# A change to a kernel

A Trainium2 kernel in raw Bass. Each change is traced through the code before it is run; then its result is given, and at the end why.

## The inputs

From the reference program:

~~~python
kernel_name = 'mk_prb_d1_jaxref_r4_a31bfd'
_drawn_inputs = setup_inputs
def setup_inputs(seed: int=0):
    np.random.seed(seed)
    _w = jnp.asarray
    def _L0_attn_setup():
        import jax, jax.numpy as jnp
        import numpy as np
        import math
        B, L, D_MODEL = (2, 512, 256)
        NUM_HEADS = 16
        FEATURE_DIM = 16
        HEAD_DIM = D_MODEL // NUM_HEADS
        EPS = 1e-12
        def taylor_exp(x):
            d = x.shape[-1]
            r2 = math.sqrt(2.0)
            rd = math.sqrt(d)
            rrd = math.sqrt(rd)
            x2 = (x[..., :, None] * x[..., None, :]).reshape(*x.shape[:-1], d * d) / r2
            ones = jnp.ones_like(x[..., :1])
            return jnp.concatenate([ones, x / rrd, x2 / rd], axis=-1)
        key = jax.random.key(seed)
        k0, k1, k2, k3, k4 = jax.random.split(key, 5)
        hidden_states = jax.random.normal(k0, (B, L, D_MODEL), dtype=jnp.float32)
        s = 1.0 / math.sqrt(D_MODEL)
        Wq = jax.random.normal(k1, (FEATURE_DIM * NUM_HEADS, D_MODEL), dtype=jnp.float32) * s
        Wk = jax.random.normal(k2, (FEATURE_DIM * NUM_HEADS, D_MODEL), dtype=jnp.float32) * s
        Wv = jax.random.normal(k3, (NUM_HEADS * HEAD_DIM, D_MODEL), dtype=jnp.float32) * s
        Wo = jax.random.normal(k4, (D_MODEL, NUM_HEADS * HEAD_DIM), dtype=jnp.float32) * s
        return {'hidden_states': hidden_states, 'Wq': Wq, 'Wk': Wk, 'Wv': Wv, 'Wo': Wo}
    _L0_attn_in = _L0_attn_setup()
    def _L0_ffn_setup():
        import jax, jax.numpy as jnp
        import numpy as np
        E = 8
        TOP_K = 2
        DIM = 256
        HID = 512
        key = jax.random.key(seed)
        k1, k2, k3, k4, k5 = jax.random.split(key, 5)
        s = 0.02
        x = jax.random.normal(k1, (2, 512, DIM), dtype=jnp.float32)
        Wg = jax.random.normal(k2, (DIM, E), dtype=jnp.float32) * s
        W1 = jax.random.normal(k3, (E, DIM, HID), dtype=jnp.float32) * s
        W2 = jax.random.normal(k4, (E, DIM, HID), dtype=jnp.float32) * s
        W3 = jax.random.normal(k5, (E, HID, DIM), dtype=jnp.float32) * s
        return {'x': x, 'Wg': Wg, 'W1': W1, 'W2': W2, 'W3': W3}
    _L0_ffn_in = _L0_ffn_setup()
    _d = {'L0_attn_hidden_states': _L0_attn_in['hidden_states'], 'L0_attn_Wq': _L0_attn_in['Wq'], 'L0_attn_Wk': _L0_attn_in['Wk'], 'L0_attn_Wv': _L0_attn_in['Wv'], 'L0_attn_Wo': _L0_attn_in['Wo'], 'L0_ffn_Wg': _L0_ffn_in['Wg'], 'L0_ffn_W1': _L0_ffn_in['W1'], 'L0_ffn_W2': _L0_ffn_in['W2'], 'L0_ffn_W3': _L0_ffn_in['W3']}
    _x0 = _d['L0_attn_hidden_states']
    _d['L0_attn_hidden_states'] = jax.random.normal(jax.random.fold_in(jax.random.key(seed), 1), (8, 512, 256), dtype=_x0.dtype)
    del _x0
    return _d
def setup_inputs(seed=0):
    import zlib
    import numpy as np
    out = dict(_drawn_inputs(seed))
    spreads = {}
    factors = {'L0_ffn_Wg': 3.884, 'L0_ffn_W1': 3.387, 'L0_ffn_W2': 3.356, 'L0_ffn_W3': 3.354}
    for name, (base, spread) in spreads.items():
        noise = np.random.default_rng([zlib.crc32(name.encode()), seed]).standard_normal(out[name].shape)
        drawn = base * np.exp(spread * noise) if base else spread * noise
        out[name] = jnp.asarray(drawn.astype(out[name].dtype))
    for name, factor in factors.items():
        out[name] = (out[name] * factor).astype(out[name].dtype)
    return out
~~~

## The kernel

This version passes the check below. Parts that the changes do not touch are left out, as marked.

~~~python
from contextlib import ExitStack
import concourse.bass as bass
from concourse import mybir
P = 128
NTOK = 4096
D = 256
NB = NTOK // P
NBATCH = 8
NE = 8
HID = 512
H = 16
NT = 2 * NB + NE - 1
NEG = -3.0e38
HA = 17
GR = 4
XW = D + NE + 8
VW = D + NE
PAIRS = 2 * NTOK // NBATCH
SPARE = 2 * NTOK
# ... lines 20 to 28 stand in the diff
I32 = mybir.dt.int32
U32 = mybir.dt.uint32
ALU = mybir.AluOpType
ACT = mybir.ActivationFunctionType
AX = mybir.AxisListType
# ... lines 34 to 36 left out
def slot_b(n):
    b, qd = divmod(n, 4)
    steps = [("T", b, 0)] if qd == 0 else []
    if n:
        steps.append(("t", (n - 1) // 4, (n - 1) % 4))
    if qd == 0:
        steps.append(("c", b, 2))
    elif qd == 1:
        steps += [("x", b + 1, 0), ("x", b + 1, 1)] if b < LAST else []
    elif qd == 2:
        steps += [("c", b + 1, 0)] if b < LAST else []
    else:
        steps.append(("y", b, 0))
        steps += [("c", b + 1, 1)] if b < LAST else []
    return steps
def slot_c(n):
    b, qd = divmod(n, 4)
    if qd == 0:
        return ([("y", b - 1, 1)] if b else []) + [("c", b, 3), ("r", b, 0)]
    if qd == 1:
        return ([("o", b - 1, 0)] if b else []) + ([("v", b + 1, 0), ("v", b + 1, 1)] if b < LAST else [])
    if qd == 2:
        return ([("v", b + 1, 2), ("v", b + 1, 3)] if b < LAST else []) + ([("o", b - 1, 1)] if b else [])
    return [("C", b + 1, 0)] if b < LAST else [("G", 0, 0)]
# ... lines 61 to 67 stand in the diff
    steps = list(FIRST)
    for n in range(NQ):
        steps += slot_a(n) + slot_b(n) + slot_c(n)
# ... lines 71 to 76 left out
def build(nc, x, wqk, wv, wo, w12, w3, out):
    with ExitStack() as ctx:
# ... lines 79 to 87 left out
            def take(self, name, words, dt=F32, shape=None):
                lo, self.at = self.at, self.at + -(-words // 8) * 8
                assert self.at <= self.hi, (name, self.at, self.hi)
                n = words * 2 if dt == BF16 else words
                t = nc.alloc_sbuf_tensor_at(name, [P, n], dt, offset=org + 4 * lo)[:, :]
                if shape is None:
                    return t
                dims = "abcdef"[:len(shape)]
                return t.rearrange(f"p ({' '.join(dims)}) -> p {' '.join(dims)}", **dict(zip(dims, shape)))
        keep = Region(0, 344)
        ident = keep.take("ident", P)
        glist = keep.take("glist", 72, I32)
        texp = keep.take("texp", 72, I32)
        km = keep.take("km", 2)
        pidx = keep.take("pidx", 2, I32)
        pf = keep.take("pf", 2)
        warm = keep.take("warm", 1)
        A0 = room - 49152
        B0, D0, E0 = A0 + 8192, A0 + 16384, A0 + 32768
        W3h = Region(A0, B0).take("w3h", 8192, F32R, (NE * 4, D))
        W3l = Region(B0, D0).take("w3l", 8192, F32R, (NE * 4, D))
        W3r = Region(B0, D0).take("w3r", 8192, F32, (NE * 4, D))
        W12h = Region(D0, E0).take("w12h", 16384, F32R, (NE * 4, HID))
        W12l = Region(E0, room).take("w12l", 16384, F32R, (NE * 4, HID))
        W12r = Region(E0, room).take("w12r", 16384, F32, (NE * 4, HID))
        banks = ctx.enter_context(nc.psum_tensor("banks", [P, 8, 512], F32))
# ... lines 114 to 121 left out
        rq = Region(344, A0)
        Ks = rq.take("Ks", 2048, F32, (2, 2, 512))
        below = rq.take("below", 128, F32, (4, 32))
        Cs = rq.take("Cs", 128, F32, (4, 32))
        CT = rq.take("CT", 16, F32, (4, 4))
# ... lines 127 to 132 stand in the diff
        cb = rq.take("cb", NE)
        off = rq.take("off", NE)
        sel = rq.take("sel", 64, F32, (NBATCH, NE))
        cumt = rq.take("cumt", NE)
        gapt = rq.take("gapt", NE)
        rown = rq.take("rown", P)
        lists = rq.take("lists", P)
# ... lines 140 to 153 left out
        rw = w3_lo(6, 8)
# ... lines 155 to 159 left out
        gt8 = rr.take("gt8", 64, F32, (NE, NE))
        step8 = rr.take("step8", 64, F32, (NBATCH, NE))
        iota = rr.take("iota", P)
        i128 = rr.take("i128", 32)
        ge8 = rr.take("ge8", 64, F32, (NE, NE))
# ... lines 165 to 168 left out
        i8m = rr.take("i8m", NE)
        tl = rr.take("tl", NE)
        end = rr.take("end", NE)
        of = rr.take("of", 4)
        ones = rw.take("ones", P)
# ... lines 174 to 180 stand in the diff
        wqk_r = rs.take("wqk_r", 1024, F32, (2, 512))
        wv_r = rs.take("wv_r", 2 * VW, F32, (2, VW))
        wo_r = rs.take("wo_r", 512, F32, (2, D))
        xa = [w12_lo(n).take(f"xa{i}", 1024, F32, (4, D)) for i, n in enumerate((8, 10, 13, 15))]
        r8 = Region(D0 + 8192, D0 + 11264)
        xb = [r8.take(f"xb{i}", 4 * XW, F32, (4, XW)) for i in range(2)]
        Wvh = r8.take("Wvh", 2 * VW, F32R, (2, VW))
        zero = r8.take("zero", XW)
        sm = r8.take("sm", 32, F32, (2, 4, 4))
        q9 = w12_lo(9)
        Wvl = q9.take("Wvl", 2 * VW, F32R, (2, VW))
        iota_i = q9.take("iota_i", P, I32)
        ids_i = q9.take("ids_i", 32, I32)
        st6 = q9.take("st6", 48, F32, (2, 4, 6))
        mv = q9.take("mv", 16, F32, (2, 4, 2))
        xTh = w12_hi(11).take("xTh", 1024, F32R, (2, 512))
        xTl = w12_lo(11).take("xTl", 1024, F32R, (2, 512))
        Wqh = w12_hi(12).take("Wqh", 1024, F32R, (2, 512))
# ... lines 199 to 203 left out
        Woh = r15.take("Woh", 512, F32R, (2, D))
        Wol = r15.take("Wol", 512, F32R, (2, D))
        i8 = iota[:, 0:NE]
        xs_d = nc.dram_tensor("xs_scr", (SPARE + P, XW), F32, kind="Internal").ap()
        xin = x.rearrange("(b i p) c -> b p i c", i=4, p=P)
        ores = out[0:NTOK, :].rearrange("(b i p) c -> b p i c", i=4, p=P)
        signals("c_ones", "c_id", "c_z", "c_cs0", "c_below", "c_one", "c_onesb", "c_trib", "c_iota", "c_ids", "c_p",
# ... lines 211 to 220 stand in the diff
            m, n = MISC[key]
            e.wait_ge(s[f"m{m}"], n)
# ... lines 223 to 226 left out
        def bb(ap, n=NB):
            return ap.unsqueeze(2).to_broadcast([P, n, NE])
        def be(ap, n=NB):
            return ap.unsqueeze(1).to_broadcast([P, n, NE])
        def unit(n):
            return slice(2 * n, 2 * n + 2)
        def rows(n):
            return slice(4 * n, 4 * n + 4)
        def x_landed(e, b):
            e.wait_ge(s[f"d_x{b % 4}"], 16 * (b // 4 + (b % 4 != 0)))
# ... lines 237 to 247 stand in the diff
                done(e, "o", b, h)
                e.dma_start(ores[b][:, 2 * h:2 * h + 2, :], xa[b % 4][:, 2 * h:2 * h + 2, :]).then_inc(s[f"d_o{b % 4}"], 16)
            def load_w12(n):
                e.dma_start(W12r[:, unit(n), :], w12[:, unit(n), :]).then_inc(s[f"d_w{n}"], 16)
            def load_w3(n):
                e.dma_start(W3r[:, rows(n), :], w3[:, rows(n), :]).then_inc(s[f"d_t{n}"], 16)
            for b in range(NBATCH):
                if b == 0:
                    e.wait_ge(s["v_wa"], 3)
                if b < 4:
                    load_w12(2 * b)
                if b == LAST:
                    e.wait_ge(s["p_qk"], 4 * NBATCH)
# ... lines 261 to 263 left out
                if b == LAST - 1:
                    e.wait_ge(s["p_v"], 4 * NBATCH)
# ... lines 266 to 291 left out
            e.wait_ge(s["p_t"], NQ)
# ... lines 293 to 295 left out
            e.wait_ge(s["v_te"], 1)
            load_w3(6)
            e.wait_ge(s["p_o"], 2 * NBATCH)
# ... lines 299 to 303 left out
        def gpsimd_program(e):
            e.memset(ones[:], 1.0).then_inc(s["c_ones"], 1)
            e.wait_ge(s["c_ones"], 1)
# ... lines 307 to 312 stand in the diff
            e.memset(below[:], 0.0).then_inc(s["c_below"], 1)
# ... lines 314 to 345 stand in the diff
                    e.wait_ge(s["p_gt"], t - GR + 1)
                e.indirect_dma_start(xg[:, t % GR, :], None, xs_d,
                                     bass.IndirectOffsetOnAxis(glist[:, t:t + 1].bitcast(U32), 0)).then_inc(s[f"d_g{t % GR}"], 16)
            def scatter(t):
# ... lines 350 to 353 left out
                    e.wait_ge(s["d_z"], 32)
                else:
# ... lines 356 to 365 stand in the diff
            e.wait_ge(s["d_xs1"], 512)
            e.wait_ge(s["d_z"], 32)
# ... lines 368 to 383 stand in the diff
                    if n >= 2 and h == 0:
                        e.wait_ge(s["p_av"], n - 1)
                    e.activation(T0[n % 2][:, 2 * h:2 * h + 2, :], banks[:, 2 * h:2 * h + 2, :], ACT.Square, scale=0.25,
# ... lines 387 to 394 left out
            def squares2(n):
                e.wait_ge(s["p_s"], 5 * n + 5)
                e.activation(T2[:], banks[:, 0:4, 0:256], ACT.Square, scale=0.25, bias=1.0).then_inc(s["a_s"], 1)
            def step(kind, b, k):
                if kind == "x":
                    e.wait_ge(s["p_x"], 2 * b + k + 1)
                    if b:
                        e.wait_ge(s["p_qk"], 4 * b)
                    e.activation(xTh[:, k, :], bank("x", b, k), ACT.Copy).then_inc(s["a_xh"], 1)
                elif kind == "c" and k % 2 == 0:
                    e.wait_ge(s["p_qk"], 4 * b + k + 1)
                    release(e.activation(Qs[k // 2][:], bank("c", b, k), ACT.Copy), "c", b, k)
                elif kind == "C":
                    e.wait_ge(s["p_c"], b + 1)
                    if b:
                        e.wait_ge(s["p_ct"], b)
                    else:
                        e.wait_ge(s["c_cs0"], 1)
                    release(e.activation(Cs[:, :, 0:HA], bank("C", b, 0)[:, 0:4 * HA].rearrange("p (r c) -> p r c", r=4),
                                         ACT.Copy), "C", b, 0)
                elif kind == "y":
                    e.wait_ge(s["p_y"], 2 * b + k + 1)
# ... lines 417 to 422 stand in the diff
            def w12_high(n):
                e.wait_ge(s[f"d_w{n}"], 16)
                e.activation(W12h[:, unit(n), :], W12r[:, unit(n), :], ACT.Copy).then_inc(s["a_wh"], 1)
# ... lines 426 to 437 stand in the diff
                b, qd = divmod(n, 4)
                squares0(n)
                for item in slot_a(n):
                    step(*item)
                if (b, qd) in W12_WITH:
                    u = W12_WITH[b, qd]
                    if u == 8:
                        e.wait_ge(s["p_x"], 2 * NBATCH - 2)
                        e.wait_ge(s["d_xs0"], 512)
                    elif u == 9:
# ... lines 448 to 459 stand in the diff
                e.wait_ge(s["p_gt"], t + 1)
                if t:
                    e.wait_ge(s["p_g"], t)
                e.activation(xgh[:], banks[:, 4, 0:256].rearrange("p (k n) -> p k n", k=2), ACT.Copy).then_inc(s["a_gt"], 1)
            def high_s(t):
# ... lines 465 to 467 left out
                e.activation(sTh[:], banks[:, 5, :], ACT.Copy).then_inc(s["a_st"], 1)
# ... lines 469 to 472 left out
            for t in range(NT + 1):
                if t >= 1:
                    high_s(t - 1)
                if t < NT:
                    e.wait_ge(s["p_h"], t + 1)
                    e.activation(hs[:], banks[:, 2 * (t % 2), :], ACT.Silu).then_inc(s["a_si"], 1)
                if t + 1 < NT:
                    expert_x(t + 1)
                if t + 1 < NE:
                    if t == 0:
                        e.wait_ge(s["p_av"], NQ)
                    w3_high(t + 1)
                if UNITS + t < 16:
                    if t == 2:
                        e.wait_ge(s["p_y"], 2 * NBATCH)
                    elif t == 3:
# ... lines 489 to 501 stand in the diff
                for t in range(4):
# ... lines 503 to 533 stand in the diff
            def w12_low(n):
                e.wait_ge(s["a_wh"], n + 1)
                e.tensor_tensor(W12l[:, unit(n), :], W12r[:, unit(n), :], W12h[:, unit(n), :].bitcast(F32),
                                ALU.subtract).then_inc(s["v_wl"], 1)
            def w3_low(n):
                e.wait_ge(s["a_th"], n + 1)
                e.tensor_tensor(W3l[:, rows(n), :], W3r[:, rows(n), :], W3h[:, rows(n), :].bitcast(F32),
                                ALU.subtract).then_inc(s["v_tl"], 1)
            def copy_yw(n):
# ... lines 543 to 546 left out
                e.tensor_tensor(yw[:, n % 2, :].rearrange("p (i m) -> p i m", i=4), banks[:, 4, :].rearrange("p (i m) -> p i m", i=4),
                                CT[:, n % 4, :].unsqueeze(2).to_broadcast([P, 4, P]), ALU.add).then_inc(s["v_yw"], 1)
            def normalise(b, qd):
# ... lines 550 to 553 left out
                e.tensor_scalar(rd[:, u], y4[:, :, :, 16], 2e-12, None, ALU.add).then_inc(s["v_rd"], 1)
# ... lines 555 to 557 left out
                if b:
                    e.wait_ge(s["p_y"], 2 * (b - 1) + qd // 2 + 1)
                i = e.tensor_tensor(yn[:, :, 64 * qd:64 * qd + 64].rearrange("p i (r c) -> p i r c", r=4), y4[:, :, :, 0:16],
                                    rd[:, u].unsqueeze(3).to_broadcast([P, 4, 4, 16]), ALU.mult)
                release(i, "t", b, qd)
            def step(kind, b, k):
                if kind == "x":
                    e.wait_ge(s["a_xh"], 2 * b + k + 1)
                    release(e.tensor_tensor(xTl[:, k, :], bank("x", b, k), xTh[:, k, :].bitcast(F32), ALU.subtract), "x", b, k)
                elif kind == "c" and k % 2:
                    e.wait_ge(s["p_qk"], 4 * b + k + 1)
                    if k == 1 and b:
                        e.wait_ge(s["p_s"], 5 * (4 * b - 2))
                    elif k == 3 and b:
                        e.wait_ge(s["p_s"], 5 * (4 * b))
                    e.wait_ge(s["c_km"], 1)
# ... lines 574 to 576 left out
                elif kind == "v":
                    e.wait_ge(s["p_v"], 4 * b + k + 1)
# ... lines 579 to 581 left out
                    e.tensor_copy(L[:, k, :], bank("v", b, k)[:, D:VW]).then_inc(s["v_rt"], 1)
# ... lines 583 to 595 left out
                elif kind == "G":
                    e.wait_ge(s["p_gl"], 1)
# ... lines 598 to 601 left out
                elif kind == "o":
                    e.wait_ge(s["p_o"], 2 * b + k + 1)
                    xr = xa[b % 4][:, 2 * k:2 * k + 2, :]
# ... lines 605 to 610 stand in the diff
                then(e.tensor_reduce(ix[:], eq[:], AX.X, ALU.min))
# ... lines 612 to 618 stand in the diff
                then(e.tensor_tensor(gx[:, 0, :], m12[:, 1], m12[:, 0], ALU.subtract), "v_d")
            def gates(b):
                w = xb[b % 2][:, :, D:D + NE]
                e.wait_ge(s["a_ex"], b + 1)
                then(e.tensor_scalar(gx[:, 1, :], gx[:, 0, :], 1.0, None, ALU.add))
                then(e.reciprocal(gx[:, 1, :], gx[:, 1, :]))
                then(e.tensor_tensor(gx[:, 2, :], gx[:, 0, :], gx[:, 1, :], ALU.mult))
                then(e.tensor_tensor(w, oh[:, 0], bb(gx[:, 1, :], 4), ALU.mult))
                then(e.tensor_tensor(eq[:], oh[:, 1], bb(gx[:, 2, :], 4), ALU.mult))
                then(e.tensor_tensor(w, w, eq[:], ALU.add), "v_cw")
            def places(b):
                o = bank("r", b, 0)
                e.wait_ge(s["p_rk"], b + 1)
# ... lines 632 to 641 left out
                then(e.tensor_scalar(slots[:, :, 4 * b:4 * b + 4], sf[:], float(PAIRS * b), None, ALU.add), "v_slots")
            def tiles():
                then(e.tensor_tensor(c32[:], cum[:, NBATCH, :].unsqueeze(2).to_broadcast([P, NE, 32]),
                                     i128[:].unsqueeze(1).to_broadcast([P, NE, 32]), ALU.is_gt))
                then(e.tensor_reduce(tl[:], c32[:], AX.X, ALU.add))
                then(e.tensor_scalar(tl[:], tl[:], 1.0, None, ALU.max))
# ... lines 648 to 654 stand in the diff
                then(e.tensor_scalar(rk[:, 1, :], i8, of[:, 0:1], None, ALU.is_equal))
                then(e.tensor_tensor(rk[:, 2, :], rk[:, 1, :], tl[:], ALU.mult))
# ... lines 657 to 674 stand in the diff
                then(e.tensor_tensor(cmp[:], iota[:, 0:72].unsqueeze(2).to_broadcast([P, 72, 7]),
                                     end[:, 0:7].unsqueeze(1).to_broadcast([P, 72, 7]), ALU.is_ge))
# ... lines 677 to 744 stand in the diff
                e.wait_ge(s["a_gt"], t + 1)
                e.tensor_tensor(xgl[:], banks[:, 4, 0:256].rearrange("p (k n) -> p k n", k=2), xgh[:].bitcast(F32),
                                ALU.subtract).then_inc(s["v_gt"], 1)
            def low_s(t):
                e.wait_ge(s["a_st"], t + 1)
                e.tensor_tensor(sTl[:], banks[:, 5, :], sTh[:].bitcast(F32), ALU.subtract).then_inc(s["v_st"], 1)
            def weigh_y(t):
# ... lines 752 to 755 left out
                e.tensor_scalar(yo[:, t % 2, :], banks[:, 6 + t % 2, 0:256], xg[:, t % GR, bass.ds(expert + D, 1)], None,
                                ALU.mult).then_inc(s["v_yo"], 1)
# ... lines 758 to 778 left out
        def tensor_program(e):
            def scores(n, part):
                b, qd = divmod(n, 4)
# ... lines 782 to 798 left out
            def attend(n):
                b, qd = divmod(n, 4)
# ... lines 801 to 814 left out
            def step(kind, b, k):
# ... lines 816 to 832 stand in the diff
                elif kind == "v":
                    for j in range(2):
                        done(e, "x", b, j)
                    e.wait_ge(s["v_wa"], 2)
# ... lines 837 to 840 left out
                    i.then_inc(s["p_v"], 1)
# ... lines 842 to 866 left out
                elif kind == "o":
                    for j in range(2):
                        done(e, "y", b, j)
                    e.wait_ge(s["v_wa"], 3)
# ... lines 871 to 876 left out
                elif kind == "r":
                    e.wait_ge(s["v_M"], b + 1)
# ... lines 879 to 883 left out
                    i.then_inc(s["p_rk"], 1)
                elif kind == "G":
                    e.wait_ge(s["v_li"], 1)
                    e.transpose(o[:, 0:P], lists[:], ident[:]).then_inc(s["p_gl"], 1)
            def free(key):
# ... lines 889 to 894 stand in the diff
                scores(n, 0)
# ... lines 896 to 907 left out
            def transpose_g(t):
                e.wait_ge(s[f"d_g{t % GR}"], 16 * (t // GR + 1))
                if t:
                    e.wait_ge(s["v_gt"], t)
# ... lines 912 to 980 left out
def kernel(L0_attn_hidden_states, L0_attn_Wq, L0_attn_Wk, L0_attn_Wv, L0_attn_Wo,
# ... lines 982 to 990 left out
    wq, wk, wv, wo = (np.asarray(w).T for w in (L0_attn_Wq, L0_attn_Wk, L0_attn_Wv, L0_attn_Wo))
    wqk = np.stack([stacked(wq), stacked(wk)], axis=2).reshape(D, 512)
# ... lines 993 to 1009 left out
~~~

## The check

Each version is built for the chip and then run in the instruction-level simulator with its race detector on. The run must end, and the outputs must be finite and agree with the reference within bounds. A version can fail by a data race, a semaphore race, a deadlock, NaN or inf, wrong values, a read of memory that it has not written, or a refusal by the build. The simulator fills memory that was never written with NaN and refuses most reads of bytes that still belong to an earlier tile.

## Change 1, to the kernel above

~~~diff
--- before.py
+++ after.py
@@ -20,9 +20,11 @@
 LAST = NBATCH - 1
 NQ = 4 * NBATCH
 UNITS = 10
-W12_BY_POOL = (12, 14)
+WARM = 20
+W12_BY_POOL = (0, 1, 2, 3, 4, 5, 6, 7, 12, 14)
 W12_WITH = {(1, 0): 0, (1, 2): 1, (2, 0): 2, (2, 2): 3, (3, 0): 4, (3, 2): 5, (4, 0): 6, (4, 2): 7, (6, 3): 8,
             (7, 3): 9}
+W12_POOL_WITH = {(1, 0): 0, (1, 3): 1, (2, 0): 2, (2, 3): 3, (3, 0): 4, (3, 3): 5, (4, 0): 6, (4, 3): 7}
 F32 = mybir.dt.float32
 BF16 = mybir.dt.bfloat16
 F32R = mybir.dt.float32r
@@ -61,7 +63,7 @@
 def sends_with(n):
     b, qd = divmod(n, 4)
     return (b, 4 * qd - 4, 4 * qd) if qd in (1, 2) else None
-FIRST = (("x", 0, 0), ("x", 0, 1), ("c", 0, 0), ("c", 0, 1))
+FIRST = (("x", 0, 0), ("x", 0, 1), ("c", 0, 1), ("c", 0, 0))
 END = (("t", LAST, 3), ("y", LAST, 1), ("o", LAST, 0), ("o", LAST, 1))
 def misc_uses():
     table, used = {}, [0, 0, 0]
@@ -127,6 +129,7 @@
         rd = rq.take("rd", 32, F32, (2, 4, 4))
         slots = rq.take("slots", 64, I32, (2, NB))
         cmp = rq.take("cmp", 72 * 7, F32, (72, 7))
+        part = rq.take("part", P)
         tf = rq.take("tf", 72)
         cum = rq.take("cum", 72, F32, (NE + 1, NE))
         gap = rq.take("gap", 64, F32, (NBATCH, NE))
@@ -174,7 +177,6 @@
         trib = rw.take("trib", P // 2, BF16)
         onesb = rw.take("onesb", P // 2, BF16)
         Mb = rw.take("Mb", 16, BF16)
-        part = rw.take("part", P)
         dummy = rw.take("dummy", P)
         sf = rr.take("sf", 8, F32, (2, 4))
         rs = Region(D0, D0 + 8192)
@@ -211,10 +213,10 @@
                 "c_km", "c_b4", "d_z", "d_wqk", "d_wv", "d_wo", *(f"d_xc{i}" for i in range(4)),
                 *(f"d_x{i}" for i in range(4)), "d_xs0", "d_xs1", *(f"d_o{i}" for i in range(4)),
                 *(f"d_w{i}" for i in range(16)), *(f"d_t{i}" for i in range(NE)),
-                "v_bn", "v_ag", "v_nt", "v_id", "c_pad", "v_xn", "p_x", "a_xh", "a_wa", "v_wa", "p_qk", "p_v",
+                "v_bn", "v_ag", "v_ve", "a_ln", "a_rt", "v_nt", "g_id", "c_const", "v_xn", "p_x", "a_xh", "a_wa", "v_wa", "p_qk", "p_v",
                 "p_s", "a_s", "g_mk", "p_av", "v_yw", "p_c", "p_ct", "p_t", "v_rd", "v_yn", "p_y", "a_yt", "p_o",
                 "m0", "m1", "m2", "a_wh", "v_wl", "g_wl", "a_th", "v_tl",
-                "v_rt", "v_M", "p_rk", "v_d", "a_ex", "v_slots", "v_te", "v_cw", "v_spare", "v_li", "p_gl", *(f"d_g{i}" for i in range(GR)), "p_gt", "a_gt", "v_gt", "p_h", "p_g",
+                "v_rt", "v_M", "p_rk", "v_d", "a_ex", "v_slots", "v_te", "v_cw", "v_li", "p_gl", *(f"d_g{i}" for i in range(GR)), "p_gt", "a_gt", "v_gt", "p_h", "p_g",
                 "a_si", "v_mu", "p_st", "a_st", "v_st", "p_yo", "v_yo", "d_sc")
         MISC, USED = misc_uses()
         def done(e, *key):
@@ -237,11 +239,14 @@
         def out_sent(e, b):
             e.wait_ge(s[f"d_o{b % 4}"], 32 * (b // 4 + 1))
         def sync_program(e):
-            for i in range(4):
+            for i in (0, 2):
                 e.dma_start(xa[0][:, i, :], xin[0][:, i, :]).then_inc(s[f"d_xc{i}"], 16)
-            for b in range(1, 4):
+            e.dma_start(wqk_r[:], wqk).then_inc(s["d_wqk"], 16)
+            e.dma_start(xa[1][:], xin[1]).then_inc(s["d_x1"], 16)
+            e.dma_start(wo_r[:], wo).then_inc(s["d_wo"], 16)
+            for b in (2, 3):
                 e.dma_start(xa[b][:], xin[b]).then_inc(s[f"d_x{b}"], 16)
-            e.wait_ge(s["v_spare"], 1)
+            e.wait_ge(s["c_z"], 2)
             e.dma_start(xs_d[SPARE:SPARE + P, :], zero[:]).then_inc(s["d_z"], 16)
             e.dma_start(out[NTOK:NTOK + P, :], zero[:, 0:D]).then_inc(s["d_z"], 16)
             def store_out(b, h):
@@ -307,6 +312,11 @@
             e.affine_select(out=ident[:], in_=ones[:], pattern=[[-1, P]], compare_op=ALU.is_equal, fill=0.0,
                             base=0, channel_multiplier=1).then_inc(s["c_id"], 1)
             e.iota(pidx[:, 0:1], pattern=[[0, 1]], base=0, channel_multiplier=1).then_inc(s["c_p"], 1)
+            e.iota(iota_i[:], pattern=[[1, P]], base=0, channel_multiplier=0).then_inc(s["c_iota"], 1)
+            e.iota(ids_i[:], pattern=[[P, NB]], base=0, channel_multiplier=1).then_inc(s["c_ids"], 1)
+            e.memset(onesb[:], 1.0).then_inc(s["c_onesb"], 1)
+            e.affine_select(out=trib[:], in_=ones[:], pattern=[[1, P]], compare_op=ALU.is_gt, fill=0.0,
+                            base=0, channel_multiplier=-1).then_inc(s["c_trib"], 1)
             for u in range(2):
                 e.memset(vau[u].rearrange("p i h c -> p (i h) c")[:, :, 16:17], 1.0).then_inc(s["c_one"], 1)
             e.memset(Cs[:], 0.0).then_inc(s["c_cs0"], 1)
@@ -314,32 +324,54 @@
             e.wait_ge(s["c_below"], 1)
             for j in range(4):
                 e.memset(below[:, j, j:4], 1.0).then_inc(s["c_below"], 1)
+            e.wait_ge(s["c_iota"], 1)
+            e.tensor_copy(iota[:], iota_i[:]).then_inc(s["c_const"], 1)
+            e.memset(cum[:, 0, :], 0.0).then_inc(s["c_const"], 1)
+            e.wait_ge(s["c_const"], 2)
+            e.tensor_scalar(i8m[:], i8, -8.0, None, ALU.add).then_inc(s["c_const"], 1)
+            e.affine_select(out=gt8[:], in_=ones[:, 0:64].rearrange("p (i j) -> p i j", j=NE), pattern=[[1, NE], [-1, NE]],
+                            compare_op=ALU.is_gt, fill=0.0, base=0, channel_multiplier=0).then_inc(s["c_const"], 1)
+            e.affine_select(out=ge8[:], in_=ones[:, 0:64].rearrange("p (i j) -> p i j", j=NE), pattern=[[1, NE], [-1, NE]],
+                            compare_op=ALU.is_ge, fill=0.0, base=0, channel_multiplier=0).then_inc(s["c_const"], 1)
+            e.tensor_scalar(i128[:], iota[:, 0:32], 128.0, None, ALU.mult).then_inc(s["c_const"], 1)
+            e.tensor_scalar(dummy[:], iota[:], float(SPARE), None, ALU.add).then_inc(s["c_const"], 1)
+            for u in range(2):
+                e.memset(xb[u][:, :, D + NE:XW], 0.0).then_inc(s["c_const"], 1)
             e.memset(zero[:], 0.0).then_inc(s["c_z"], 1)
-            for u in range(2):
-                e.memset(xb[u][:, :, D + NE:XW], 0.0).then_inc(s["c_pad"], 1)
-            e.memset(onesb[:], 1.0).then_inc(s["c_onesb"], 1)
-            e.affine_select(out=trib[:], in_=ones[:], pattern=[[1, P]], compare_op=ALU.is_gt, fill=0.0,
-                            base=0, channel_multiplier=-1).then_inc(s["c_trib"], 1)
-            e.iota(iota_i[:], pattern=[[1, P]], base=0, channel_multiplier=0).then_inc(s["c_iota"], 1)
-            e.iota(ids_i[:], pattern=[[P, NB]], base=0, channel_multiplier=1).then_inc(s["c_ids"], 1)
+            e.wait_ge(s["c_z"], 1)
+            e.iota(zero[:, D + NE:D + NE + 1].bitcast(I32), pattern=[[0, 1]], base=NTOK, channel_multiplier=1).then_inc(s["c_z"], 1)
             def mask(n):
                 for v, sq in ((T0[n % 2][:, :, 0:P], 2), (T1[:, :, 0:P], 4), (T1[:, :, 384:512], 4), (T2[:, :, 0:P], 5)):
                     e.wait_ge(s["a_s"], 5 * n + sq)
                     e.affine_select(out=v, in_=v, pattern=[[0, 4], [1, P]], compare_op=ALU.is_ge, fill=-1.0, base=0,
                                     channel_multiplier=-1).then_inc(s["g_mk"], 1)
+            def number(b):
+                e.wait_ge(s["c_ids"], 1)
+                e.wait_ge(s["c_const"], 9)
+                if b >= 2:
+                    e.wait_ge(s[f"d_xs{b % 2}"], 128 * (b // 2))
+                e.tensor_copy(xb[b % 2][:, :, D + NE].bitcast(I32), ids_i[:, 4 * b:4 * b + 4]).then_inc(s["g_id"], 1)
+                e.wait_ge(s["g_id"], b + 1)
             def send(b, i0, i1):
-                e.wait_ge(s["v_xn"], b + 1)
-                e.wait_ge(s["v_id"], b + 1)
+                if i0 == 0:
+                    number(b)
+                e.wait_ge(s["v_xn"], 4 * b + 4)
                 e.wait_ge(s["v_slots"], b + 1)
                 e.wait_ge(s["v_cw"], b + 1)
                 for i in range(i0, i1):
                     k, blk = divmod(i, 4)
                     e.indirect_dma_start(xs_d, bass.IndirectOffsetOnAxis(slots[:, k, 4 * b + blk:4 * b + blk + 1].bitcast(U32), 0),
                                          xb[b % 2][:, blk, :], None).then_inc(s[f"d_xs{b % 2}"], 16)
+            def w12_low(n):
+                e.wait_ge(s["a_wh"], n + 1)
+                e.tensor_tensor(W12l[:, unit(n), :], W12r[:, unit(n), :], W12h[:, unit(n), :].bitcast(F32),
+                                ALU.subtract).then_inc(s["g_wl"], 1)
             for n in range(NQ):
                 mask(n)
                 if sends_with(n):
                     send(*sends_with(n))
+                if divmod(n, 4) in W12_POOL_WITH:
+                    w12_low(W12_POOL_WITH[divmod(n, 4)])
             def gather(t):
                 if t >= GR:
                     e.wait_ge(s["d_sc"], 16 * (t - GR + 1))
@@ -356,10 +388,6 @@
                     e.wait_ge(s["d_sc"], 16 * t)
                 e.indirect_dma_start(out, bass.IndirectOffsetOnAxis(xg[:, t % GR, D + NE:D + NE + 1].bitcast(U32), 0), yo[:, t % 2, :], None,
                                      compute_op=ALU.add).then_inc(s["d_sc"], 16)
-            def w12_low(n):
-                e.wait_ge(s["a_wh"], n + 1)
-                e.tensor_tensor(W12l[:, unit(n), :], W12r[:, unit(n), :], W12h[:, unit(n), :].bitcast(F32),
-                                ALU.subtract).then_inc(s["g_wl"], 1)
             done(e, "G", 0, 0)
             e.wait_ge(s["p_s"], 5 * NQ)
             e.wait_ge(s["d_xs0"], 512)
@@ -368,16 +396,16 @@
             for t in range(GR):
                 gather(t)
             for t in range(NT):
-                if t and t + GR <= NT:
-                    gather(t + GR - 1)
                 if UNITS + t in W12_BY_POOL:
                     w12_low(UNITS + t)
                 scatter(t)
+                if t and t + GR <= NT:
+                    gather(t + GR - 1)
             e.wait_ge(s["d_sc"], 16 * NT)
         def scalar_program(e):
-            e.dma_start(wqk_r[:], wqk).then_inc(s["d_wqk"], 16)
+            for i in (1, 3):
+                e.dma_start(xa[0][:, i, :], xin[0][:, i, :]).then_inc(s[f"d_xc{i}"], 16)
             e.dma_start(wv_r[:], wv).then_inc(s["d_wv"], 16)
-            e.dma_start(wo_r[:], wo).then_inc(s["d_wo"], 16)
             def squares0(n):
                 for h in range(2):
                     e.wait_ge(s["p_s"], 5 * n + h + 1)
@@ -417,6 +445,12 @@
                     if b:
                         e.wait_ge(s["p_o"], 2 * b)
                     e.activation(yTh[:, k, :], bank("y", b, k), ACT.Copy).then_inc(s["a_yt"], 1)
+            def root(b):
+                u = b % 2
+                e.wait_ge(s["v_ve"], b + 1)
+                e.activation(sm[:, u, 1, :], sm[:, u, 0, :], ACT.Ln).then_inc(s["a_ln"], 1)
+                e.wait_ge(s["a_ln"], b + 1)
+                e.activation(sm[:, u, 1, :], sm[:, u, 1, :], ACT.Exp, scale=-0.5).then_inc(s["a_rt"], 1)
             def exponent(b):
                 e.wait_ge(s["v_d"], b + 1)
                 e.activation(gx[:, 0, :], gx[:, 0, :], ACT.Exp).then_inc(s["a_ex"], 1)
@@ -426,12 +460,15 @@
             def w3_high(n):
                 e.wait_ge(s[f"d_t{n}"], 16)
                 e.activation(W3h[:, rows(n), :], W3r[:, rows(n), :], ACT.Copy).then_inc(s["a_th"], 1)
+            root(0)
             e.wait_ge(s["d_wqk"], 16)
             e.activation(Wqh[:], wqk_r[:], ACT.Copy).then_inc(s["a_wa"], 1)
             e.wait_ge(s["d_wv"], 16)
             e.activation(Wvh[:], wv_r[:], ACT.Copy).then_inc(s["a_wa"], 1)
             for item in FIRST:
                 step(*item)
+                if item == ("x", 0, 1):
+                    root(1)
             e.wait_ge(s["d_wo"], 16)
             e.activation(Woh[:], wo_r[:], ACT.Copy).then_inc(s["a_wa"], 1)
             for n in range(NQ):
@@ -448,12 +485,16 @@
                         e.wait_ge(s["p_x"], 2 * NBATCH)
                         e.wait_ge(s["d_xs1"], 512)
                     w12_high(u)
+                if qd == 0 and b:
+                    exponent(b)
                 squares1(n)
+                if qd == 2 and b < NBATCH - 2:
+                    root(b + 2)
+                elif n == 0:
+                    exponent(0)
                 for item in slot_b(n):
                     step(*item)
                 squares2(n)
-                if qd == 0:
-                    exponent(b)
                 for item in slot_c(n):
                     step(*item)
             def expert_x(t):
@@ -489,13 +530,13 @@
                         e.wait_ge(s["p_o"], 2 * NBATCH)
                     w12_high(UNITS + t)
         def vector_program(e):
-            count = {"v_rt": 0, "v_M": 0, "v_d": 0, "v_slots": 0, "v_te": 0, "v_cw": 0, "v_spare": 0,
-                     "v_li": 0, "v_nt": 0}
+            count = {"v_rt": 0, "v_M": 0, "v_d": 0, "v_slots": 0, "v_te": 0, "v_cw": 0, "v_li": 0,
+                     "v_nt": 0}
             def then(instruction, name="v_rt"):
                 count[name] += 1
                 instruction.then_inc(s[name], 1)
                 e.wait_ge(s[name], count[name])
-            def stats(b):
+            def sums(b):
                 u = b % 2
                 if b:
                     x_landed(e, b)
@@ -503,31 +544,28 @@
                     if b == 0:
                         e.wait_ge(s[f"d_xc{t}"], 16)
                     e.bn_stats(st6[:, u, t, :], xa[b % 4][:, t, :]).then_inc(s["v_bn"], 1)
+            def variance(b):
+                u = b % 2
                 e.wait_ge(s["v_bn"], 4 * b + 4)
                 for t in range(4):
                     e.bn_aggr(mv[:, u, t, :], st6[:, u, t, :]).then_inc(s["v_ag"], 1)
                 e.wait_ge(s["v_ag"], 4 * b + 4)
+                e.tensor_scalar(sm[:, u, 0, :], mv[:, u, :, 1], 1e-5, None, ALU.add).then_inc(s["v_ve"], 1)
             def rsqrt(b):
                 u = b % 2
                 v, r, a = sm[:, u, 0, :], sm[:, u, 1, :], sm[:, u, 2, :]
-                then(e.tensor_scalar(v, mv[:, u, :, 1], 1e-5, None, ALU.add), "v_nt")
-                then(e.tensor_scalar(a.bitcast(I32), v.bitcast(I32), 1, None, ALU.logical_shift_right), "v_nt")
-                then(e.tensor_scalar(r.bitcast(I32), a.bitcast(I32), -1.0, float(0x5F3759DF), ALU.mult, ALU.add), "v_nt")
-                for _ in range(3):
-                    then(e.scalar_tensor_tensor(a, v, -0.5, r, ALU.mult, ALU.mult), "v_nt")
-                    then(e.tensor_tensor(a, a, r, ALU.mult), "v_nt")
-                    then(e.scalar_tensor_tensor(r, a, 1.5, r, ALU.add, ALU.mult), "v_nt")
+                e.wait_ge(s["a_rt"], b + 1)
+                then(e.scalar_tensor_tensor(a, v, -0.5, r, ALU.mult, ALU.mult), "v_nt")
+                then(e.tensor_tensor(a, a, r, ALU.mult), "v_nt")
+                then(e.scalar_tensor_tensor(r, a, 1.5, r, ALU.add, ALU.mult), "v_nt")
             def norm_x(b):
                 u = b % 2
                 if b >= 2:
                     e.wait_ge(s["p_x"], 2 * (b - 2) + 2)
                     e.wait_ge(s[f"d_xs{u}"], 128 * (b // 2))
                 for t in range(4):
-                    i = e.tensor_scalar(xb[u][:, t, 0:D], xa[b % 4][:, t, :], mv[:, u, t, 0:1], sm[:, u, 1, t:t + 1],
-                                        ALU.subtract, ALU.mult)
-                i.then_inc(s["v_xn"], 1)
-            def ids(b):
-                e.tensor_copy(xb[b % 2][:, :, D + NE].bitcast(I32), ids_i[:, 4 * b:4 * b + 4]).then_inc(s["v_id"], 1)
+                    e.tensor_scalar(xb[u][:, t, 0:D], xa[b % 4][:, t, :], mv[:, u, t, 0:1], sm[:, u, 1, t:t + 1],
+                                    ALU.subtract, ALU.mult).then_inc(s["v_xn"], 1)
             def w_low(n, lo, raw, hi):
                 e.wait_ge(s["a_wa"], n)
                 e.tensor_tensor(lo[:], raw[:], hi[:].bitcast(F32), ALU.subtract).then_inc(s["v_wa"], 1)
@@ -605,6 +643,7 @@
                     release(e.tensor_tensor(xr, bank("o", b, k).rearrange("p (i c) -> p i c", i=2), xr, ALU.add), "o", b, k)
             def top(b, k):
                 e.wait_ge(s["v_rt"], count["v_rt"])
+                e.wait_ge(s["c_const"], 9)
                 then(e.tensor_reduce(m12[:, k], L[:], AX.X, ALU.max))
                 then(e.tensor_tensor(eq[:], L[:], bb(m12[:, k], 4), ALU.is_equal))
                 then(e.tensor_tensor(eq[:], eq[:], be(i8m[:], 4), ALU.mult))
@@ -612,7 +651,7 @@
                 then(e.tensor_tensor(oh[:, k], be(i8m[:], 4), bb(ix[:], 4), ALU.is_equal))
                 if k == 0:
                     then(e.scalar_tensor_tensor(L[:], oh[:, 0], NEG, L[:], ALU.mult, ALU.add))
-                    return
+            def both(b):
                 if b:
                     e.wait_ge(s["p_rk"], b)
                 then(e.tensor_tensor(Mb[:].rearrange("p (b e) -> p b e", e=NE), oh[:, 0], oh[:, 1], ALU.add), "v_M")
@@ -648,7 +687,7 @@
                 then(e.tensor_tensor(ge8[:], ge8[:], be(tl[:], NE), ALU.mult))
                 then(e.tensor_reduce(end[:], ge8[:], AX.X, ALU.add))
                 then(e.tensor_tensor(tl[:], end[:], tl[:], ALU.subtract))
-            def rows_of_tiles():
+            def tile_starts():
                 then(e.tensor_scalar(rk[:, 0, :], end[:], pf[:, 0:1], None, ALU.is_le))
                 then(e.tensor_reduce(of[:, 0:1], rk[:, 0, :], AX.X, ALU.add))
                 then(e.tensor_scalar(of[:, 0:1], of[:, 0:1], 7.0, None, ALU.min))
@@ -657,18 +696,23 @@
                 then(e.tensor_reduce(of[:, 1:2], rk[:, 2, :], AX.X, ALU.add))
                 then(e.tensor_scalar(of[:, 1:2], of[:, 1:2], -128.0, pf[:, 1:2], ALU.mult, ALU.add))
                 then(e.tensor_scalar(rown[:], iota[:], of[:, 1:2], None, ALU.add))
+            def tile_gaps():
                 then(e.tensor_tensor(sel[:], cum[:, 1:NE + 1, :], be(rk[:, 1, :], NE), ALU.mult))
                 then(e.tensor_reduce(cumt[:], sel[:], AX.X, ALU.add))
                 then(e.tensor_copy(step8[:, 0:1, :], gap[:, 0:1, :]))
                 then(e.tensor_tensor(step8[:, 1:NE, :], gap[:, 1:NE, :], gap[:, 0:NE - 1, :], ALU.subtract))
-            def rows_by_batch():
                 then(e.tensor_tensor(sel[:], step8[:], be(rk[:, 1, :], NE), ALU.mult))
                 then(e.tensor_reduce(gapt[:], sel[:], AX.X, ALU.add))
-                then(e.tensor_scalar(lists[:], rown[:], gapt[:, 0:1], None, ALU.add))
-                for b in range(1, NBATCH):
-                    then(e.tensor_scalar(part[:], rown[:], cumt[:, b - 1:b], gapt[:, b:b + 1], ALU.is_ge, ALU.mult))
-                    then(e.tensor_tensor(lists[:], lists[:], part[:], ALU.add))
-                then(e.tensor_tensor(lists[:], lists[:], dummy[:], ALU.subtract))
+            def tile_rows(h):
+                half = slice(64 * h, 64 * h + 64)
+                c64 = cmp[:, 0:64, :]
+                then(e.tensor_tensor(c64, rown[:, half].unsqueeze(2).to_broadcast([P, 64, 7]),
+                                     cumt[:, 0:7].unsqueeze(1).to_broadcast([P, 64, 7]), ALU.is_ge))
+                then(e.tensor_tensor(c64, c64, gapt[:, 1:8].unsqueeze(1).to_broadcast([P, 64, 7]), ALU.mult))
+                then(e.tensor_reduce(part[:, half], c64, AX.X, ALU.add))
+            def all_rows():
+                then(e.scalar_tensor_tensor(lists[:], rown[:], gapt[:, 0:1], dummy[:], ALU.add, ALU.subtract))
+                then(e.tensor_tensor(lists[:], lists[:], part[:], ALU.add))
                 then(e.scalar_tensor_tensor(lists[:], rown[:], cumt[:, NE - 1:NE], lists[:], ALU.is_lt, ALU.mult))
                 then(e.tensor_tensor(lists[:], lists[:], dummy[:], ALU.add), "v_li")
             def experts():
@@ -677,68 +721,79 @@
                 then(e.tensor_reduce(tf[:], cmp[:], AX.X, ALU.add))
                 then(e.tensor_copy(texp[:], tf[:]), "v_te")
             e.memset(banks[:, 4, :], 0.0).then_inc(s["c_b4"], 1)
-            stats(0)
-            rsqrt(0)
-            norm_x(0)
             e.wait_ge(s["c_p"], 1)
             then(e.tensor_scalar(pidx[:, 1:2], pidx[:, 0:1], 4, 1, ALU.logical_shift_right, ALU.bitwise_and))
             then(e.tensor_copy(km[:, 1:2], pidx[:, 1:2]))
             then(e.tensor_copy(pf[:, 0:1], pidx[:, 0:1]))
             then(e.tensor_scalar(pf[:, 1:2], pf[:, 0:1], 128.0, None, ALU.mult))
             e.tensor_scalar(km[:, 0:1], km[:, 1:2], -1.0, 1.0, ALU.mult, ALU.add).then_inc(s["c_km"], 1)
+            sums(0)
+            variance(0)
+            rsqrt(0)
+            norm_x(0)
             w_low(1, Wql, wqk_r, Wqh)
-            w_low(2, Wvl, wv_r, Wvh)
             for item in FIRST:
                 step(*item)
-            stats(1)
-            w_low(3, Wol, wo_r, Woh)
-            rsqrt(1)
-            norm_x(1)
-            e.wait_ge(s["c_iota"], 1)
-            then(e.tensor_copy(iota[:], iota_i[:]))
-            then(e.tensor_scalar(dummy[:], iota[:], float(SPARE), None, ALU.add))
-            then(e.memset(cum[:, 0, :], 0.0))
-            then(e.tensor_tensor(gt8[:], bb(i8, NE), be(i8, NE), ALU.is_gt))
-            e.wait_ge(s["c_z"], 1)
-            then(e.tensor_scalar(zero[:, D + NE:D + NE + 1].bitcast(I32), pf[:, 0:1], float(NTOK), None, ALU.add), "v_spare")
-            e.wait_ge(s["c_ids"], 1)
-            e.wait_ge(s["c_pad"], 2)
-            ids(0)
-            ids(1)
-            then(e.tensor_scalar(i8m[:], i8, -8.0, None, ALU.add))
-            then(e.tensor_scalar(i128[:], iota[:, 0:32], 128.0, None, ALU.mult))
-            then(e.tensor_tensor(ge8[:], bb(i8, NE), be(i8, NE), ALU.is_ge))
+                if item == ("x", 0, 1):
+                    w_low(2, Wvl, wv_r, Wvh)
+                    sums(1)
+                    variance(1)
+                    rsqrt(1)
+                    norm_x(1)
+            def before_b(n):
+                b, qd = divmod(n, 4)
+                if n == 0:
+                    top(0, 0)
+                    top(0, 1)
+                    both(0)
+                elif qd == 1:
+                    gates(b)
+                elif qd == 2 and b < NBATCH - 2:
+                    variance(b + 2)
+                elif qd == 3 and b < LAST:
+                    top(b + 1, 1)
+                elif n == NQ - 2:
+                    tile_gaps()
+                elif n == NQ - 1:
+                    experts()
+            def after_b(n):
+                if n == NQ - 3:
+                    tiles()
+                elif n == NQ - 2:
+                    tile_rows(0)
+            def after_c(n):
+                b, qd = divmod(n, 4)
+                if n == 0:
+                    w_low(3, Wol, wo_r, Woh)
+                elif qd == 1 and b < NBATCH - 2:
+                    sums(b + 2)
+                elif qd == 2 and b < LAST:
+                    top(b + 1, 0)
+                    if b < NBATCH - 2:
+                        rsqrt(b + 2)
+                elif qd == 3 and b < LAST:
+                    both(b + 1)
+                    if b < NBATCH - 2:
+                        norm_x(b + 2)
+                elif n == NQ - 3:
+                    tile_starts()
+                elif n == NQ - 2:
+                    tile_rows(1)
+                    all_rows()
+                if (b, qd) in W12_WITH and W12_WITH[b, qd] not in W12_BY_POOL:
+                    w12_low(W12_WITH[b, qd])
             for n in range(NQ):
-                b, qd = divmod(n, 4)
                 if n:
                     copy_yw(n - 1)
                 for item in slot_a(n):
                     step(*item)
-                if n == 0:
-                    top(0, 0)
-                    top(0, 1)
-                for item in slot_b(n) + slot_c(n):
+                before_b(n)
+                for item in slot_b(n):
                     step(*item)
-                if qd == 0:
-                    gates(b)
-                if b < NBATCH - 2:
-                    if qd == 1:
-                        stats(b + 2)
-                        rsqrt(b + 2)
-                    elif qd == 3:
-                        norm_x(b + 2)
-                        ids(b + 2)
-                if qd >= 2 and b < LAST:
-                    top(b + 1, qd - 2)
-                if (b, qd) in W12_WITH:
-                    w12_low(W12_WITH[b, qd])
-                if n == NQ - 4:
-                    tiles()
-                elif n == NQ - 3:
-                    rows_of_tiles()
-                    rows_by_batch()
-                elif n == NQ - 2:
-                    experts()
+                after_b(n)
+                for item in slot_c(n):
+                    step(*item)
+                after_c(n)
             copy_yw(NQ - 1)
             step("t", LAST, 3)
             def expert_x(t):
@@ -816,17 +871,18 @@
                 free((kind, b, k))
                 o = bank(kind, b, k)
                 if kind == "x":
-                    e.wait_ge(s["v_xn"], b + 1)
                     e.wait_ge(s["c_id"], 1)
                     for t in range(4):
+                        e.wait_ge(s["v_xn"], 4 * b + t + 1)
                         i = e.transpose(o[:, t * P:(t + 1) * P], xb[b % 2][:, t, k * P:(k + 1) * P], ident[:])
                     i.then_inc(s["p_x"], 1)
                 elif kind == "c":
-                    for j in range(2):
-                        done(e, "x", b, j)
                     e.wait_ge(s["v_wa"], 1)
                     for j in range(2):
+                        e.wait_ge(s["a_xh"], 2 * b + j + 1)
                         for q, (ai, wi) in enumerate(PARTS):
+                            if q == 2:
+                                done(e, "x", b, j)
                             i = e.matmul(o, (Wqh, Wql)[wi][:, j, k * P:(k + 1) * P], (xTh, xTl)[ai][:, j, :],
                                          start=(j == 0 and q == 0), stop=(j == 1 and q == 2))
                     i.then_inc(s["p_qk"], 1)
@@ -889,6 +945,9 @@
                 m, n = MISC[key]
                 if n > 1:
                     e.wait_ge(s[f"m{m}"], n - 1)
+            e.wait_ge(s["c_id"], 1)
+            for _ in range(WARM):
+                e.transpose(banks[:, 0, 0:P], ident[:], ident[:])
             for item in FIRST:
                 step(*item)
             for n in range(NQ):
~~~

### Trace

1. Hunks in order.
- Constants: `WARM`, a longer `W12_BY_POOL`, a new `W12_POOL_WITH`.
- `FIRST`: `("c", 0, 1)` now precedes `("c", 0, 0)`.
- `part` moves from `rw` to `rq`.
- Signals: `v_id`, `c_pad`, `v_spare` leave; `v_ve`, `a_ln`, `a_rt`, `g_id`, `c_const` arrive.
- Sync and scalar: input loads split differently; the spare store waits `c_z` 2.
- GpSimd: builds the constants, writes ids in `number`, runs `w12_low` for units 0 to 7; the tail gather moves after the scatter.
- Scalar: `root` (Ln, Exp); `exponent` moves.
- Vector: `stats` split; `rsqrt` has one Newton step; tile-list code rewritten; work moved into `before_b`, `after_b`, `after_c`.
- Tensor: per-block `v_xn`, finer waits in "c", warm-up transposes.

2. Constants on GpSimd. `c_const` increments: iota 1, `cum` 2, `i8m` 3, `gt8` 4, `ge8` 5, `i128` 6, `dummy` 7, two `xb` pads 8 and 9. `i8m` and `dummy` read `iota` only after `wait_ge(c_const, 2)`. The old `gt8` was `bb(i8) > be(i8)`, that is i > j; the new pattern `[[1, NE], [-1, NE]]` with `is_gt` also gives i > j. `top` waits 9. The spare index comes from iota with base `NTOK` after `c_z` 1, and sync waits `c_z` 2. These values agree.

3. `root` and `rsqrt`. `variance(b)` increments `v_ve` to b+1. `root` waits for that, Ln writes `sm[:, u, 1, :]`, `a_ln` is awaited, and Exp with scale -0.5 gives v^-0.5. `rsqrt` waits `a_rt` b+1. The step is r·(1.5 − 0.5·v·r²), which matches the lines. `root(2)` at n=2 overwrites u=0 after `variance(2)`, which follows `norm_x(0)` in Vector order, with `v_ve` awaited. Closed.

4. `v_xn` now counts 4 per batch; the transposes wait `4 * b + t + 1` and `send` waits `4 * b + 4`. `norm_x` increments once per t. Consistent.

5. `FIRST` reordered. Question: do all waits on `p_qk` still name the right product? Tensor runs the list in order: x(0,0), x(0,1), c(0,1), c(0,0). Each "c" ends with `i.then_inc(s["p_qk"], 1)`. So `p_qk` becomes 1 when c(0,1) completes and 2 when c(0,0) completes. Readers:
- Scalar, k=0: `e.wait_ge(s["p_qk"], 4 * b + k + 1)`, so it waits for 1.
- Vector, k=1: the same expression, so it waits for 2.
Before the change, c(0,0) came first and the value 1 meant that c(0,0) was ready. Now 1 means c(0,1) only. Scalar then runs `release(e.activation(Qs[k // 2][:], bank("c", b, k), ACT.Copy), "c", b, k)` on the c(0,0) bank.

6. Could another wait order that read behind c(0,0)'s matmuls? On Scalar the items before it are the two "x" copies, waiting `p_x` 1 and 2, and `root(1)`, waiting `v_ve` 2. `v_ve` 2 comes from Vector's `variance(1)`, reached after its "x" steps, `w_low(2, ...)` and `sums(1)`. None of these waits on a "c" product; Vector's c(0,1), which waits `p_qk` 2, comes after this block. The weight copies wait on DMAs only. So nothing ties the read to c(0,0).

7. What overlaps. Tensor starts c(0,0) after `free`, then issues six matmuls (j 0..1, three parts) into the bank. `p_qk` reaches 1 at the end of c(0,1), just before or while these run. Scalar may read that bank then. The Trainium skill's PSUM page states that a TensorE write and a ScalarE read in one bank and quadrant at the same time collide and that the hardware does not arbitrate. Even without overlap in time, the read holds an earlier product or a partial sum. Could `free` close it? It makes Tensor wait for the previous user's release of that bank, not Scalar for Tensor. The race stands on every schedule as an unordered pair.

8. Later batches. In `slot_b` and `slot_c` the order is c(b+1,0) at qd 2, c(b+1,1) at qd 3, c(b,2) and c(b,3) at qd 0. There `4b+k+1` matches issue order. Only batch 0 is affected.

9. Tensor "c" finer waits. Parts q=0 and 1 run after `a_xh`, and at q==2 `done(e, "x", b, j)` covers `xTl`, assuming the unseen `PARTS` puts the low x part last. c(0,0) after c(0,1) meets waits already satisfied. Vector's wait of 2 for c(0,1) needs c(0,0) to be issued; that needs a bank freed by an x step already behind it or by another release, and the bank table is not fully printed. No deadlock is shown.

10. `number` reads `ids_i` late. `ids_i` lies in `q9 = w12_lo(9)`, behind `Wvl` (528 words) and `iota_i` (128). The old `ids(7)` ran on Vector at n=23, ahead of batch 7's "x" steps, and so ahead of the "v" products that sync awaits with `e.wait_ge(s["p_v"], 4 * NBATCH)`. Now `number(7)` runs on GpSimd at n=29, while "v" of batch 7 ends at n=26. If the load after that wait is unit 9, which holds `Wvl`, it would overwrite `ids_i` before the read. The load line is left out, so this is a probable second race, not the main finding.

11. GpSimd `w12_low`. Unit 0 at n=4 waits `a_wh` 1, which Scalar gives at (1,0) before `squares1(4)`; unit 7 at (4,3) follows Scalar's (4,2). Vector skips these units. The consumers' waits are left out.

12. Tile lists. `tiles` at NQ-3, `tile_starts` after it, `tile_gaps`, both `tile_rows` and `all_rows` at NQ-2, `experts` at NQ-1 last, so `v_te` still follows every read of `dummy` and `end` before `load_w3(6)`. `part` has both halves written before `all_rows`. `cmp` is reused serially. Closed.

13. Warm-up. Twenty transposes write bank 0 after `c_id` 1, ahead of any other use on the same queue; Vector's memset is in bank 4. Harmless.

14. Weighing. The swapped `FIRST` with an unchanged `p_qk` threshold leaves Scalar's read of c(0,0) unordered against Tensor's writes, at the very start and on every schedule. The `ids_i` suspicion comes later and is the same kind. Wrong values could follow, but the detector should meet the PSUM access first. The forecast is a data race.

Verdict before the run: it fails with a data race (chance of passing: 4 in 100).

### Result

The version failed with a data race.

~~~text
PsumBankConflict: PSUM bank conflict (core 0): Activation READ(banks) and the earlier PE WRITE(banks) both use PSUM bank 5, partitions 0-31, and nothing orders them: the earlier instruction is PE instruction #40 and engine Activation is only synchronized with PE instructions through #34.
Prior Instruction I-6383 :  PE Matmult wait:S[m1]>=1 out=[dt.float32@banks_set+2560:[[4096, 128], [1, 512]]] in=[dt.float32r@xTl_137_set+512:[[1024, 128], [1, 512]], dt.float32r@Wqh_138_set+512:[[1024, 128], [1, 128]]] start_tensor_calc=False stop_tensor_calc=True tile_size=(128, 128) tile_position=(0, 0)  update:S[p_qk]++1
Current Instruction I-1815 : ACT Activation wait:S[p_qk]>=1 out=[dt.float32@Qs0_87_set:[[512, 128], [1, 512]]] in=[dt.float32@banks_set+2560:[[4096, 128], [1, 512]], 0, 1, 0] func=ActivationFunctionType.Copy  update:S[m0]++1
~~~

## Trying a fix

Step 5 found it: the Activation wait `p_qk` >= 1 covers c(0,1), while bank 5 is written through PE #40 for c(0,0). The repair exchanges both batch-0 thresholds and keeps `FIRST`. Step 10's likely `ids_i` race is mended in `rw`, where `part` left room.

~~~diff
--- before.py
+++ after.py
@@ -179,4 +179,5 @@
         Mb = rw.take("Mb", 16, BF16)
         dummy = rw.take("dummy", P)
+        ids_i = rw.take("ids_i", 32, I32)
         sf = rr.take("sf", 8, F32, (2, 4))
         rs = Region(D0, D0 + 8192)
@@ -193,5 +194,4 @@
         Wvl = q9.take("Wvl", 2 * VW, F32R, (2, VW))
         iota_i = q9.take("iota_i", P, I32)
-        ids_i = q9.take("ids_i", 32, I32)
         st6 = q9.take("st6", 48, F32, (2, 4, 6))
         mv = q9.take("mv", 16, F32, (2, 4, 2))
@@ -431,5 +431,5 @@
                     e.activation(xTh[:, k, :], bank("x", b, k), ACT.Copy).then_inc(s["a_xh"], 1)
                 elif kind == "c" and k % 2 == 0:
-                    e.wait_ge(s["p_qk"], 4 * b + k + 1)
+                    e.wait_ge(s["p_qk"], 4 * b + k + 1 if b or k else 2)
                     release(e.activation(Qs[k // 2][:], bank("c", b, k), ACT.Copy), "c", b, k)
                 elif kind == "C":
@@ -604,5 +604,5 @@
                     release(e.tensor_tensor(xTl[:, k, :], bank("x", b, k), xTh[:, k, :].bitcast(F32), ALU.subtract), "x", b, k)
                 elif kind == "c" and k % 2:
-                    e.wait_ge(s["p_qk"], 4 * b + k + 1)
+                    e.wait_ge(s["p_qk"], 4 * b + k + 1 if b or k > 1 else 1)
                     if k == 1 and b:
                         e.wait_ge(s["p_s"], 5 * (4 * b - 2))
~~~

Scalar now waits for c(0,0), Vector for c(0,1), in Tensor's order. The 32 words of `ids_i` fit where `part` left 128. Their last read precedes Pool's mask of unit 30, which likely orders it before `v_te` and `load_w3(6)`. No new wait makes a cycle. Left-out consumer waits of the units moved to Pool, and other moved work, could still hide a fault, but a pass is more likely than not. Chance of passing: 77 in 100.

The patched version passed the check.

The pass confirms that the two exchanged batch-0 thresholds order Scalar's and Vector's copies behind their own products, with `FIRST` kept; it was not run on a chip. This cures the fault and adds no wait: Scalar's count rises from 1 to 2 and Vector's falls from 2 to 1. The move of `ids_i` to `rw` was never run alone: both the overwrite it answers and the order before `load_w3(6)` rest partly on left-out lines.

## Why change 1 failed

The rule is that a count names work by its order of issue: a waiter that means one product needs a count of at least that product's place among the "c" products in the tensor queue, whatever its index `k`. That follows from the code. Before the change c(0,0) came first in `FIRST`, so in every batch `4 * b + k + 1` was also that place, and the value 1 meant c(0,0)'s own product. Vector's unchanged wait of 2 for c(0,1) was merely late, not unsafe.

A chip could be harmed too: by the Trainium skill's PSUM page, a TensorE write and a ScalarE read in one bank and quadrant at once collide and the hardware does not arbitrate, and an early read gets unfinished data (not run).

The trace in hindsight. Step 5 decided it, with step 6 showing that no other wait covers the read. Step 7 is false where it says "Even without overlap in time, the read holds an earlier product or a partial sum": a late enough read, after all six matmuls, gets the finished product.

The result settles the pair and the bank; it does not settle step 10. That step rests on left-out load lines; the patched version takes `ids_i` out of `q9`, so the suspected overwrite by unit 9 is gone there, and whether it was real is not run. Steps 9 and 11 also rest partly on left-out lines (`PARTS`, the bank table, the consumers' waits). The pass of the patched version shows no deadlock from the new order.

To carry over. When a change reorders instructions that increment one shared semaphore, recompute for each waiter which product its count now stands for, including readers on other engines whose lines the change does not touch.
